# A change to a kernel

A Trainium2 kernel in raw Bass. Each change is traced through the code before it is run; then its result is given, and at the end why.

## The inputs

From the reference program:

~~~python
kernel_name = 'mk_adaln_d1_jaxref_r2_a8e631'
~~~

The reference program's inputs, by name, type and shape:

~~~text
L0_attn_x: float32 [2, 4096, 512]
L0_attn_time_maa_x: float32 [512]
L0_attn_time_maa_wkvrg: float32 [5, 512]
L0_attn_tm_w1: float32 [512, 160]
L0_attn_tm_w2: float32 [5, 32, 512]
L0_attn_time_decay: float32 [512]
L0_attn_td_w1: float32 [512, 64]
L0_attn_td_w2: float32 [64, 512]
L0_attn_time_faaaa: float32 [16, 32]
L0_attn_Wr: float32 [512, 512]
L0_attn_Wk: float32 [512, 512]
L0_attn_Wv: float32 [512, 512]
L0_attn_Wg: float32 [512, 512]
L0_attn_Wo: float32 [512, 512]
L0_attn_ln_w: float32 [512]
L0_attn_ln_b: float32 [512]
L0_ffn_w_gate: float32 [1408, 512]
L0_ffn_w_up: float32 [1408, 512]
L0_ffn_w_down: float32 [512, 1408]
L0_c: float32 [2, 512]
L0_wmod: float32 [512, 3072]
~~~

## The kernel

This version passes the check below. Parts that the changes do not touch are left out, as marked.

~~~python
from contextlib import ExitStack
import math
import concourse.bass as bass
from concourse import mybir
import numpy as np
F32 = mybir.dt.float32
F32R = mybir.dt.float32r
U8 = mybir.dt.uint8
U32 = mybir.dt.uint32
ALU = mybir.AluOpType
ACT = mybir.ActivationFunctionType
AX_X = mybir.AxisListType.X
HEADS = [slice(r, r + 32) for r in range(0, 128, 32)]
E_MAX = 1e30
P = 128
B, T, C = 2, 4096, 512
H, K = 16, 32
G = C // P
HG = P // K
A_RANK, D_RANK = 32, 64
NMIX = 5
TC = 128
# ... lines 23 to 32 left out
I_FF = 1408
NB = 16
# ... lines 35 to 48 left out
    def __init__(self, ctx, nc, name, per, step=1):
        self.sem = ctx.enter_context(nc.semaphore(name))
        self.per, self.step = per, step
    def at(self, chunk, k=None):
        return chunk * (self.per * self.step) + (self.per if k is None else k) * self.step
def after(eng, signal, chunk, k=None):
    value = signal.at(chunk, k)
    if not isinstance(value, int) or value > 0:
        eng.wait_ge(signal.sem, value)
# ... lines 58 to 73 left out
def gate_of(dve, row, psum, above, below, step):
    n = 0
    for b in range(B):
        dve.tensor_scalar(above[:, b * C:(b + 1) * C], psum[b][:], 0.0, None, ALU.is_ge).then_inc(step, 1)
        dve.tensor_scalar(below[:, b * C:(b + 1) * C], psum[b][:], 0.0, None, ALU.is_lt).then_inc(step, 1)
    dve.wait_ge(step, 2 * B)
    for b in range(B):
        a, z = above[:, b * C:(b + 1) * C], below[:, b * C:(b + 1) * C]
        dve.scalar_tensor_tensor(a, psum[b][:], 0.25, a, ALU.max, ALU.mult).then_inc(step, 1)
        dve.scalar_tensor_tensor(z, psum[b][:], -0.25, z, ALU.min, ALU.mult).then_inc(step, 1)
    dve.wait_ge(step, 4 * B)
    dve.tensor_tensor(row[:].rearrange("p b n -> p (b n)"), above, below, ALU.add).then_inc(step, 1)
def attention(nc, x1, x, maa_x, maa, tm_w1, tm_w2, decay, td_w1, td_w2, faaaa, Wr, Wk, Wv, Wg, Wo,
              ln_w, ln_b, c_in, wmod, ident_in, diag_in, pick_in, ni=NI):
    with ExitStack() as ctx:
        ctx.enter_context(nc.allow_non_contiguous_dma(reason="per-channel columns, a few hundred bytes each"))
        def sb(name, shape, dt=F32):
            return ctx.enter_context(nc.sbuf_tensor(name, shape, dt))
        def sig(name, per, step=1):
            return Signal(ctx, nc, name, per, step)
        banks = ctx.enter_context(nc.psum_tensor("banks", [P, 8, 512], F32))
        bank = [banks[:, i] for i in range(8)]
# ... lines 96 to 111 left out
        neg_half = sb("neg_half", [P, B * H])
# ... lines 113 to 117 left out
        sx, xxx = sb("sx", [P, G, B, TC]), sb("xxx", [P, G, B, TC])
# ... lines 119 to 163 left out
        with nc.Block() as blk:
            @blk.sync
            def _(sp):
                def load(dst, src):
                    sp.dma_start(dst, src).then_inc(loaded, 16)
                    n_loads[0] += 1
                sp.dma_start(kvar[:, 0:2].rearrange("p a g b t -> p (a g b t)").rearrange("p (g n) -> p g n", g=G),
                             wmod[:, 0:C].rearrange("(g p) n -> p g n", p=P)).then_inc(mod_loaded, 16)
                sp.dma_start(kvar[:, 2:4].rearrange("p a g b t -> p (a g b t)").rearrange("p (g n) -> p g n", g=G),
                             wmod[:, C:2 * C].rearrange("(g p) n -> p g n", p=P)).then_inc(mod_loaded, 16)
                sp.dma_start(rcol_flat[:, 0:G * C].rearrange("p (g n) -> p g n", g=G),
                             wmod[:, 2 * C:3 * C].rearrange("(g p) n -> p g n", p=P)).then_inc(mod_loaded, 16)
# ... lines 176 to 205 left out
            def _(dve):
# ... lines 207 to 222 left out
                nc.vector.tensor_reduce(wv_mean, wv_heads, AX_X, ALU.add).then_inc(set_step, 1)
# ... lines 224 to 257 left out
        hT_done = sig("hT_done", 2)
# ... lines 259 to 319 left out
        def pe_scores(pe, c, n):
# ... lines 321 to 326 left out
            for g in range(G):
                X = (g * B + b) * Q + q
                for d in HEADS:
                    nc.tensor.matmul(sc[d, g * NS:(g + 1) * NS], kvar[d, 0, g, b, 32 * q:32 * q + 32], rcol[d, X, 0:M1], start=True, stop=True)
            for g in range(G):
                X = (g * B + b) * Q + q
# ... lines 333 to 342 left out
        def pe_y(pe, c, n):
# ... lines 344 to 350 left out
            for g in range(G):
                X = (g * B + b) * Q + q
# ... lines 353 to 439 left out
        def pe_body(pe, i, do_p, do_w, do_f, more, more2):
# ... lines 441 to 466 left out
            if more:
# ... lines 468 to 471 left out
        def act_hT(act, i):
            after(act, xnT_done, i, 1)
            after(act, xf_done_v, i - 1)
            after(act, xf_done_p, i - 1)
            if not isinstance(i, int) or i > 0:
                nc.scalar.activation(hT[:, :, :, 0:1], hT[:, :, :, TC:TC + 1], ACT.Copy).then_inc(hT_shift.sem, 1)
                after(act, hT_shift, i - 1)
            for b in range(B):
                after(act, xnT_done, i, b + 1)
                for g in range(G):
                    last = nc.scalar.activation(hT[:, g, b, 1:], XT[b][:, g * P:(g + 1) * P], ACT.Identity,
                                                bias=col_sa[:, g, b:b + 1], scale=col_ca[:, g, b:b + 1])
                last.then_inc(hT_done.sem, 1)
# ... lines 485 to 490 left out
        def act_stack(act, i):
# ... lines 492 to 494 left out
            for j in range(NMIX):
                f = ORDER[j]
                src = slice(A_RANK * (f % 4), A_RANK * (f % 4 + 1))
                for part in range(4):
                    last = nc.scalar.activation(m_stack[A_RANK * part:A_RANK * (part + 1), j, :], m_part[part % 2][src, f // 4, :], ACT.Copy)
                last.then_inc(m_stacked.sem, 1)
        def act_yT(act, c, b):
            after(act, y_done, c, 4 * b + 4)
            after(act, yS_done, c - 1)
            nc.scalar.activation(yT[:, :, b, :], YB[:].rearrange("p (g t) -> p g t", g=G), ACT.Copy).then_inc(yT_done.sem, 1)
# ... lines 505 to 508 left out
        def act_affine(act, c):
            after(act, yn_done, c)
            for g in range(G):
                last = nc.scalar.activation(yn[:, g], yn[:, g], ACT.Identity, bias=col_lnb[:, g:g + 1], scale=col_lnw[:, g:g + 1])
            last.then_inc(aff_done.sem, 1)
        def act_xn(act, i):
            after(act, nmr_done, i)
            after(act, der, i - 2)
            for b in range(B):
                last = nc.scalar.activation(xn[:, b], x_tok[:, b], ACT.Identity, bias=nmr[:, b:b + 1], scale=rstd[:, b:b + 1])
            last.then_inc(xn_done.sem, 1)
        def act_w(act, i):
# ... lines 521 to 524 left out
            nc.scalar.activation(flat4(wT), flat4(wexp), ACT.Exp, scale=-1.0).then_inc(w_done.sem, 1)
        def act_fg(act, i):
# ... lines 527 to 529 left out
            nc.scalar.activation(F4[:, :, 1:2], w4[:, :, 0:1], ACT.Copy)
            nc.scalar.activation(G4[:, :, 2:3], w4[:, :, 3:4], ACT.Copy).then_inc(fg_done.sem, 1)
        def act_k(act, i, h):
            after(act, proj_done, i, h + 1)
            nc.scalar.activation(kvar[:, 0, 2 * h:2 * h + 2].rearrange("p g b t -> p (g b t)"), PROJ[h][:], ACT.Copy).then_inc(k_done.sem, 1)
        def act_r(act, i, h):
            after(act, proj_done, i, 2 + h + 1)
            nc.scalar.activation(rT[:, 2 * h:2 * h + 2].rearrange("p g b t -> p (g b t)"), PROJ[h][:], ACT.Copy).then_inc(r_done.sem, 1)
            x0 = 2 * h * B * Q
            nc.scalar.activation(rcol[:, x0:x0 + 2 * B * Q, S1:S2].rearrange("p x (j e) -> p x j e", e=3),
                                 PROJ[h][:].rearrange("p (x j e) -> p x j e", j=8, e=4)[:, :, :, 1:4], ACT.Copy)
            for g in (2 * h, 2 * h + 1):
                x0 = g * B * Q
                last = nc.scalar.activation(rcol[:, x0:x0 + B * Q, 0:32], PROJ[h][:, (g % 2) * BT:(g % 2 + 1) * BT].rearrange("p (x t) -> p x t", t=32),
                                            ACT.Copy, scale=col_u[:, g:g + 1])
            last.then_inc(ru_done.sem, 1)
        def act_m1(act, i):
            after(act, der, i, 12)
            nc.scalar.activation(rcol[:, :, M1:M2].rearrange("p x (h t) -> p x h t", h=2), rp.rearrange("p x (h t) -> p x h t", h=2)[:, :, :, 4:16],
                                 ACT.Copy).then_inc(m1_done.sem, 1)
        kx = lambda a: kvar[:, a].rearrange("p g b t -> p (g b t)").rearrange("p (x t) -> p x t", t=32)
        def act_k32(act, i):
            after(act, derk, i, 2)
            after(act, kT_done, i - 1)
            nc.scalar.activation(kx(3)[:, :, 16:32], kx(2)[:, :, 16:32], ACT.Copy).then_inc(k32_done.sem, 1)
        def act_gu(act, i, h):
# ... lines 556 to 558 left out
            nc.scalar.activation(part(gate), SMALL[:], ACT.Tanh, scale=0.5)
            nc.scalar.activation(part(gu), SMALL[:], ACT.Copy).then_inc(gu_done.sem, 1)
        def act_body(act, i, do_p, do_w, do_f, more, more2):
# ... lines 562 to 569 left out
            if more:
# ... lines 571 to 580 left out
            if more:
                act_hT(act, i + 1)
# ... lines 583 to 590 left out
            if more:
                act_m(act, i + 1)
            if more:
# ... lines 594 to 596 left out
        def pool_rstd(pool, i):
            after(pool, mv_done, i)
            nc.gpsimd.tensor_tensor(rstd[:], ve[:], neg_half[:, 0:B], ALU.pow).then_inc(rstd_done.sem, 1)
            after(pool, rstd_done, i)
            nc.gpsimd.tensor_tensor(nmr[:], negmu[:], rstd[:], ALU.mult).then_inc(nmr_done.sem, 1)
        def pool_body(pool, i, do_p, do_w, do_f, more, more2):
            c, f = i - 1, i - 2
            def mixadd(j):
                after(pool, mixed, i, j + 1)
                nc.gpsimd.tensor_tensor(xf[:, j % NXF].rearrange("p g b t -> p (g b) t"), xf[:, j % NXF].rearrange("p g b t -> p (g b) t"),
                                        hT[:, :, :, 1:].rearrange("p g b t -> p (g b) t"), ALU.add).then_inc(xf_done_p.sem, 1)
            if do_p:
                mixadd(1)
                if more:
# ... lines 611 to 614 left out
            if do_w:
                after(pool, var_done, c)
                nc.gpsimd.tensor_tensor(yrs[:], yvar[:], neg_half[:], ALU.pow).then_inc(yrs_done.sem, 1)
        def dve_ln(dve, i):
# ... lines 619 to 628 left out
            nc.vector.tensor_scalar(ve[:], mv[:, :, 1], EPS, None, ALU.add).then_inc(mv_done.sem, 1)
        def dve_sx(dve, i):
            after(dve, hT_done, i)
            h0 = hT[:, :, :, 0:TC].rearrange("p g b t -> p (g b) t")
            h1 = hT[:, :, :, 1:].rearrange("p g b t -> p (g b) t")
            nc.vector.tensor_tensor(sx[:].rearrange("p g b t -> p (g b) t"), h0, h1, ALU.subtract).then_inc(sx_done.sem, 1)
            after(dve, sx_done, i)
            after(dve, w_done, i - 1)
            for g in range(G):
                last = nc.vector.scalar_tensor_tensor(xxx[:, g], sx[:, g], col_maax[:, g:g + 1], hT[:, g, :, 1:], ALU.mult, ALU.add)
            last.then_inc(xxx_done.sem, 1)
        def dve_m(dve, i):
            after(dve, mf_done, i)
            nc.vector.tensor_tensor(m_part[1][:, 0], m_full[:, 0], m_hi[:, 0], ALU.subtract)
            nc.vector.tensor_tensor(m_part[1][0:A_RANK, 1], m_full[0:A_RANK, 1], m_hi[0:A_RANK, 1], ALU.subtract).then_inc(m_done.sem, 1)
        def dve_mix(dve, i, j):
# ... lines 645 to 649 left out
            for g in range(G):
                last = nc.vector.scalar_tensor_tensor(xf[:, j % NXF, g], PROJ[g // 2][:, (g % 2) * BT:(g % 2 + 1) * BT].rearrange("p (b t) -> p b t", b=B),
                                                      col_maa[:, ORDER[j], g:g + 1], sx[:, g], ALU.add, ALU.mult)
            last.then_inc(mixed.sem, 1)
            if j == 0:
                after(dve, mixed, i, 1)
                nc.vector.tensor_tensor(xf[:, 0].rearrange("p g b t -> p (g b) t"), xf[:, 0].rearrange("p g b t -> p (g b) t"),
                                        hT[:, :, :, 1:].rearrange("p g b t -> p (g b) t"), ALU.add).then_inc(xf_done_v.sem, 1)
# ... lines 658 to 661 left out
        def dve_der_w(dve, i):
# ... lines 663 to 672 left out
            tt(T4[:].unsqueeze(2), G4[:, :, 0:1], w4[:, :, 0:1], ALU.mult).then_inc(der.sem, 1)
# ... lines 674 to 683 left out
            tt(T16[:].rearrange("p x e -> p (x e)").unsqueeze(2), ST[:, :, 0:1], t4[:, :, 0:1], ALU.mult).then_inc(der.sem, 1)
            after(dve, der, i, 10)
            tt(T32[:].unsqueeze(2), T16[:, :, 0:1], T16[:, :, 1:2], ALU.mult).then_inc(der.sem, 1)
        def dve_der_k(dve, i):
# ... lines 688 to 693 left out
            tt(kv[:, 2].rearrange("p (x e) -> p x e", e=4), kv[:, 1].rearrange("p (x e) -> p x e", e=4),
               ST[:].rearrange("p x e -> p (x e)").unsqueeze(2).to_broadcast([P, NX * 8, 4]), ALU.mult).then_inc(derk.sem, 1)
            after(dve, derk, i, 2)
            tt(kx(3)[:, :, 0:16], kx(2)[:, :, 0:16], T16[:, :, 1:2].to_broadcast([P, NX, 16]), ALU.mult).then_inc(derk.sem, 1)
        def dve_der_r(dve, i, more):
# ... lines 699 to 703 left out
            if more:
# ... lines 705 to 708 left out
            tt(rcol[:, :, S3:M1].unsqueeze(3), s2[:, :, :, 1:2], w5[:, :, :, 1:2], ALU.mult)
            t8 = T4[:].rearrange("p (x j) -> p x j", j=8)
            for h in range(2):
                last = tt(rcol[:, :, M2 + 8 * h:M2 + 8 * h + 8].rearrange("p x (j e) -> p x j e", e=4),
                          rp[:, :, 16 * h + 8:16 * h + 16].rearrange("p x (j e) -> p x j e", e=4),
                          t8[:, :, 4 * h + 1:4 * h + 3].unsqueeze(3).to_broadcast([P, NX, 2, 4]), ALU.mult)
            pt = PT[:].rearrange("p (x h) j -> p x h j", h=2)
            after(dve, y_done, i - 1)
            tt(r32[:, :, 0:16].rearrange("p x (j e) -> p x j e", e=4), rp[:, :, 0:16].rearrange("p x (j e) -> p x j e", e=4),
               pt[:, :, 0].unsqueeze(3).to_broadcast([P, NX, 4, 4]), ALU.mult)
            tt(rcol[:, :, X0:SEND].rearrange("p x (j e) -> p x j e", e=4), rp[:, :, 16:32].rearrange("p x (j e) -> p x j e", e=4),
               pt[:, :, 1].unsqueeze(3).to_broadcast([P, NX, 4, 4]), ALU.mult).then_inc(der.sem, 1)
            after(dve, der, i, 14)
            tt(rcol[:, :, M3:X0].rearrange("p x (h e) -> p x h e", e=4), rcol[:, :, M2:M3].rearrange("p x (h j e) -> p x h j e", j=2, e=4)[:, :, :, 1],
               T4[:].rearrange("p (x h j) -> p x h j", h=2, j=4)[:, :, :, 1].unsqueeze(3).to_broadcast([P, NX, 2, 4]), ALU.mult).then_inc(der.sem, 1)
            tt(r32[:, :, 16:32], rcol[:, :, X0:SEND], T16[:, :, 0:1].to_broadcast([P, NX, 16]), ALU.mult).then_inc(der.sem, 1)
# ... lines 725 to 731 left out
        def dve_A(dve, c, n):
# ... lines 733 to 741 left out
            nc.vector.tensor_tensor(a, sc[:, :, 0:32], diag[:].unsqueeze(1).to_broadcast([P, G, 32]), ALU.mult).then_inc(A_step.sem, 1)
            xb = (b * Q + q)
            t32 = T32[:].rearrange("p (g x) -> p g x", g=G)[:, :, xb:xb + 1].to_broadcast([P, G, K])
# ... lines 745 to 749 left out
            step = [1]
            def copy(dst, src, mask, done=None):
                settled_then(dve, mod_used, A_step, c, A_STEPS * n + step[0])
                step[0] += 1
                nc.vector.copy_predicated(dst, mask, src).then_inc((done or A_step).sem, 1)
            def level(m, keep, lo, hi, done=None):
                k, w = m - keep, 32 // m
                src = (sc[:, :, lo:hi] if lo < M1 else scm[:, :, lo - M1:hi - M1]).rearrange("p g (r k) -> p g r k", k=k)
                mask = pick[:, lo - S1:hi - S1].rearrange("p (r k) -> p r k", k=k).unsqueeze(1).to_broadcast([P, G, w, k])
                copy(a.rearrange("p g (r m) -> p g r m", m=m)[:, :, :, keep:], src, mask, done)
# ... lines 760 to 765 left out
            nc.vector.tensor_tensor(state[:, b, (q + 1) % Q], s_tmp[:], SC[n % 2][:, G * NS:G * NS + G * K].rearrange("p (g v) -> p g v", g=G), ALU.add).then_inc(state_done.sem, 1)
            level(4, 2, S2, S3)
            level(4, 3, S3, M1, A_done)
            assert step[0] == A_STEPS + 1
# ... lines 770 to 772 left out
        def dve_var(dve, c):
            after(dve, ysq_done, c)
            nc.vector.tensor_reduce(yvar[:], flat4(yn).rearrange("p (x v) -> p x v", v=K), AX_X, ALU.add).then_inc(var_done.sem, 1)
            after(dve, var_done, c, 1)
            nc.vector.tensor_scalar(yvar[:], yvar[:], 1.0 / K, EPS, ALU.mult, ALU.add).then_inc(var_done.sem, 1)
        def dve_yn(dve, c):
            after(dve, yrs_done, c)
            nc.vector.tensor_tensor(yS[:], yS[:], yrs[:].unsqueeze(2).to_broadcast([P, NX, K]), ALU.mult).then_inc(ys_scaled.sem, 1)
# ... lines 781 to 786 left out
        def dve_g(dve, c):
            after(dve, gu_done, c)
            nc.vector.scalar_tensor_tensor(flat4(gate), flat4(gate), 1.0, flat4(gu), ALU.add, ALU.mult).then_inc(g_done.sem, 1)
        def dve_out(dve, f, b):
            after(dve, wo_done, f, b + 1)
            after(dve, xres_loaded, f)
            nc.vector.tensor_tensor(xres[:, b], SMALL[:], xres[:, b], ALU.add).then_inc(x1_done.sem, 1)
        def dve_body(dve, i, do_p, do_w, do_f, more, more2):
            c, f = i - 1, i - 2
            for n in range(8):
# ... lines 797 to 802 left out
                if n == 2 and more:
# ... lines 804 to 816 left out
            if more:
# ... lines 818 to 822 left out
            if do_p:
                dve_der_r(dve, i, more)
            if more:
# ... lines 826 to 832 left out
        def run(eng, body):
# ... lines 834 to 836 left out
            per = math.gcd(ni - 5, 9)
            with eng.Fori(0, (ni - 5) // per) as lap:
                for k in range(per):
                    body(eng, per * lap + (3 + k), True, True, True, True, True)
# ... lines 841 to 844 left out
        with nc.Block() as blk:
# ... lines 846 to 858 left out
            def _(act):
                act_xn(act, 0)
                act_hT(act, 0)
# ... lines 862 to 870 left out
                dve_ln(dve, 0)
                dve_sx(dve, 0)
                dve_m(dve, 0)
                run(dve, dve_body)
W_SLICES = [(0, 480), (480, 944), (944, 1408)]
KF = I_FF // P
# ... lines 877 to 882 stand in the diff
        ctx.enter_context(nc.allow_non_contiguous_dma(reason="per-channel columns, a few hundred bytes each"))
        def sb(name, shape, dt=F32, stack=ctx):
            return stack.enter_context(nc.sbuf_tensor(name, shape, dt))
        def sig(name, per, step=1):
            return Signal(ctx, nc, name, per, step)
        bank = [ctx.enter_context(nc.psum_tensor(f"fbank{i}", [P, 512], F32)) for i in range(8)]
        gT, uT = sb("gT", [P, 2, G, I_FF], F16), sb("uT", [P, 2, G, I_FF], F16)
        dT = sb("dT", [P, 2, KF, C], F16)
# ... lines 891 to 897 stand in the diff
            raw_g, raw_u, raw_d = ts("raw_g", [P, KF, C]), ts("raw_u", [P, KF, C]), ts("raw_d", [P, G, I_FF])
            nbw = KF * NBX
            sc, inv = ts("sc", [P, 3, nbw]), ts("inv", [P, 3, nbw])
            wmax, wall, wpow = ts("wmax", [P, 3]), ts("wall", [P, 3]), ts("wpow", [P, 3])
            qa, qb, qm = ts("qa", [P, 2, I_FF]), ts("qb", [P, 2, I_FF]), ts("qm", [P, 2, I_FF])
            hi, lo = ts("hi", [P, 2, I_FF], F16), ts("lo", [P, 2, I_FF], F16)
# ... lines 904 to 906 left out
            MOD_AT = (KF + 3, KF + 6, KF + 9)
            items = [(0, r) for r in range(KF)] + [(1, r) for r in range(KF)] + [(2, r) for r in range(G)]
# ... lines 909 to 922 left out
            with nc.Block() as blk:
                @blk.sync
                def _(sp):
# ... lines 926 to 931 left out
                    for m in range(3):
                        if m < 2:
                            sp.wait_ge(b_done.sem, KF)
                        else:
                            sp.wait_ge(modf_done.sem, 2)
                        sp.dma_start(mods[m % 2], wmod[:, (3 + m) * C:(4 + m) * C].rearrange("(g p) n -> p g n", p=P)).then_inc(mod_loaded[m].sem, 16)
                @blk.scalar
                def _(act):
# ... lines 940 to 942 left out
                    nc.scalar.activation(ident16[:], ident[:], ACT.Copy).then_inc(c_ready.sem, 1)
                    def high(n):
                        t = items[n][0]
                        w = I_FF if t == 2 else C
# ... lines 947 to 949 left out
                        nc.scalar.activation(hi[:, n % 2, 0:w], qb[:, n % 2, 0:w], ACT.Copy).then_inc(hi_done.sem, 1)
                    high(0)
                    for n, (t, r) in enumerate(items):
# ... lines 953 to 955 left out
                        for part in range(2):
                            ps = bank[4 + 2 * (n % 2) + part]
                            if t < 2:
                                dst = (gT, uT)[t][:, part, :, r * P:(r + 1) * P]
                                last = nc.scalar.activation(dst, ps[:, 0:G * P // 2].bitcast(F16).rearrange("p (g n) -> p g n", g=G), ACT.Copy)
                            else:
                                last = nc.scalar.activation(dT[:, part, 0:8, r * P:(r + 1) * P], ps[:].bitcast(F16).rearrange("p (g n) -> p g n", g=8), ACT.Copy)
                                last = nc.scalar.activation(dT[:, part, 8:KF, r * P:(r + 1) * P],
                                                            bank[part][:, 0:192].bitcast(F16).rearrange("p (g n) -> p g n", g=3), ACT.Copy)
                        last.then_inc(wT_used.sem, 1)
# ... lines 966 to 972 stand in the diff
                    def times_scale(n):
                        t, r = items[n]
                        w = I_FF if t == 2 else C
                        nb = w // NB
                        blocks = lambda ap: ap.rearrange("p (n k) -> p n k", k=NB)
                        pool.wait_ge(q_step.sem, q_step.at(n, 5))
                        if n >= 2:
                            pool.wait_ge(split_done.sem, n - 1)
                        nc.gpsimd.tensor_tensor(blocks(qb[:, n % 2, 0:w]), blocks(qa[:, n % 2, 0:w]),
                                                sc[:, t, r * nb:(r + 1) * nb].unsqueeze(2).to_broadcast([P, nb, NB]), ALU.mult).then_inc(b_done.sem, 1)
                    def split(n):
                        w = I_FF if items[n][0] == 2 else C
# ... lines 985 to 987 left out
                        nc.gpsimd.tensor_tensor(lo[:, n % 2, 0:w], qb[:, n % 2, 0:w], hi[:, n % 2, 0:w], ALU.subtract).then_inc(split_done.sem, 1)
# ... lines 989 to 994 left out
                def _(dve):
                    for t in range(3):
                        dve.wait_ge(raw_loaded[t].sem, 16)
                        flat = raws[t][:].rearrange("p a b -> p (a b)").rearrange("p (n k) -> p n k", k=NB)
                        nc.vector.tensor_reduce(sc[:, t], flat, AX_X, ALU.max, apply_absolute_value=True).then_inc(row_max.sem, 1)
# ... lines 1000 to 1002 left out
                    for t in range(3):
                        nc.vector.tensor_reduce(wmax[:, t:t + 1], sc[:, t], AX_X, ALU.max).then_inc(scaled.sem, 1)
                    nc.vector.reciprocal(inv[:], sc[:]).then_inc(scaled.sem, 1)
                    dve.wait_ge(all_max.sem, 1)
                    nc.vector.tensor_scalar(wpow[:].bitcast(U32), wall[:].bitcast(U32), 0x7F800000, None, ALU.bitwise_and).then_inc(scaled.sem, 1)
                    dve.wait_ge(scaled.sem, 5)
                    nc.vector.tensor_scalar(undo[:], wpow[:], 1.0 / HEAD, None, ALU.mult).then_inc(scaled.sem, 1)
                    dve.wait_ge(scaled.sem, 6)
                    nc.vector.reciprocal(wpow[:], undo[:]).then_inc(scaled.sem, 1)
# ... lines 1012 to 1016 left out
                    for n, (t, r) in enumerate(items):
                        w = I_FF if t == 2 else C
                        nb = w // NB
                        p = n % 2
                        blocks = lambda ap: ap.rearrange("p (n k) -> p n k", k=NB)
                        bc = lambda ap: ap[:, t, r * nb:(r + 1) * nb].unsqueeze(2).to_broadcast([P, nb, NB])
# ... lines 1023 to 1025 left out
                        nc.vector.tensor_tensor(blocks(a), blocks(raws[t][:, r]), bc(inv), ALU.mult).then_inc(q_step.sem, 1)
                        dve.wait_ge(q_step.sem, q_step.at(n, 1))
                        nc.vector.tensor_scalar(m.bitcast(U32), a.bitcast(U32), 0x7F800000, None, ALU.bitwise_and).then_inc(q_step.sem, 1)
                        dve.wait_ge(q_step.sem, q_step.at(n, 2))
                        nc.vector.tensor_scalar(m, m, 1.0, MAGIC, ALU.max, ALU.mult).then_inc(q_step.sem, 1)
                        dve.wait_ge(q_step.sem, q_step.at(n, 3))
                        nc.vector.tensor_tensor(a, a, m, ALU.add).then_inc(q_step.sem, 1)
                        dve.wait_ge(q_step.sem, q_step.at(n, 4))
                        nc.vector.tensor_tensor(a, a, m, ALU.subtract).then_inc(q_step.sem, 1)
                        if n == 1:
                            dve.wait_ge(c_ready.sem, 1)
                            for b in range(B):
                                last = nc.vector.tensor_copy(c_b[:, b], c_s[:, :, b:b + 1].to_broadcast([P, G, P]))
# ... lines 1039 to 1043 left out
                        if n == MOD_AT[1] + 3:
                            dve.wait_ge(modf_done.sem, 4)
                            for b in range(B):
                                nc.vector.tensor_scalar(row_cb[:, b], bank[2 + b][:], 1.0, None, ALU.add).then_inc(row_step.sem, 1)
# ... lines 1048 to 1052 left out
                def _(pe):
# ... lines 1054 to 1063 left out
                    for n, (t, r) in enumerate(items):
# ... lines 1065 to 1068 left out
                        elif n >= 2:
                            pe.wait_ge(wT_used.sem, n - 1)
                        for part, src in enumerate((hi, lo)):
                            for k in range(G if t < 2 else KF):
                                ps = bank[4 + 2 * p + part] if k < 8 else bank[part]
                                o = (k % 8) * P // 2
                                last = nc.tensor.transpose(ps[:, o:o + P // 2].bitcast(F16), src[:, p, k * P:(k + 1) * P], ident16[:])
# ... lines 1076 to 1079 left out
        TR = bank[4:6]
        DN = bank[6:8]
        xl = sb("xl", [P, 2, C])
        stats, mv, ve, rstd = sb("statsf", [P, 2, 6]), sb("mvf", [P, 2, 2]), sb("vef", [P, 2]), sb("rstdf", [P, 2])
        negmu, nmr = sb("negmuf", [P, 2]), sb("nmrf", [P, 2])
        hx, mx = sb("hx", [P, C]), sb("mx", [P, C])
        q16x, q16h = sb("q16x", [P, C], F16), sb("q16h", [P, I_FF], F16)
        sx, ix = sb("sxf", [P, 5, NBX]), sb("ixf", [P, NBX])
        sh, ih = sb("shf", [P, 5, NBH]), sb("ihf", [P, NBH])
        s16x, s16h = sb("s16x", [P, 2, NBX], F16), sb("s16h", [P, 2, NBH], F16)
        xp, hp = sb("xp", [P, 2, 4]), sb("hp", [P, 2, 4])
        xq = sb("xq", [P, 2, C], F16)
        hq = sb("hq", [P, 2, I_FF], F16)
        xqT = sb("xqT", [P, 2, 2, G, P], F16)
        hqT = sb("hqT", [P, 2, KF, P], F16)
        sil = sb("sil", [P, 2, 480])
        h = sb("h", [P, 2, I_FF])
        mh = sb("mh", [P, I_FF])
        xr, tmpo = sb("xr", [P, 2, C]), sb("tmpo", [P, C])
        und = sb("und", [P, 2, 3])
        xl_loaded = [sig(f"xl_loaded{u}", 1, 16) for u in range(2)]
        xr_loaded = [sig(f"xr_loaded{u}", 1, 16) for u in range(2)]
        out_stored = [sig(f"out_stored{u}", 1, 16) for u in range(2)]
        st_done, mv_done, ve_done = sig("st_donef", 1), sig("mv_donef", 1), sig("ve_donef", 1)
        rstd_done, nmr_done = sig("rstd_donef", 1), sig("nmr_donef", 1)
# ... lines 1105 to 1115 stand in the diff
        scaled_out, out_done = sig("scaled_out", 1), sig("out_donef", 1)
        def two_more(n):
# ... lines 1118 to 1155 stand in the diff
            k = [0]
            def link(ins):
                ins.then_inc(step.sem, 1)
                k[0] += 1
                after(dve, step, n, k[0])
            V = nc.vector
            link(V.tensor_reduce(s[:, 0], blocks(src), AX_X, ALU.max, apply_absolute_value=True))
            link(V.tensor_scalar(s[:, 1], s[:, 0], 1.0 / 6.0, 1e-12, ALU.mult, ALU.max))
# ... lines 1164 to 1194 stand in the diff
                b, ts_ = tile_of(j + 1, u)
                sp.dma_start(xl[:, u], x1[b, ts_, :]).then_inc(xl_loaded[u].sem, 16)
            if do_m:
                after(sp, out_stored[u], j - 1)
                b, ts_ = tile_of(j, u)
                sp.dma_start(xr[:, u], x1[b, ts_, :]).then_inc(xr_loaded[u].sem, 16)
            if do_out:
# ... lines 1202 to 1206 left out
            after(dve, xl_loaded[u], j)
            nc.vector.bn_stats(stats[:, u], xl[:, u]).then_inc(st_done.sem, 1)
        def dve_ln2(dve, u, n):
            settled_then(dve, all_max.sem, st_done, n)
            nc.vector.bn_aggr(mv[:, u], stats[:, u]).then_inc(mv_done.sem, 1)
            after(dve, mv_done, n)
            nc.vector.tensor_scalar(negmu[:, u:u + 1], mv[:, u, 0:1], -1.0, None, ALU.mult)
# ... lines 1214 to 1220 stand in the diff
            lo_, hi_ = W_SLICES[s]
            w = hi_ - lo_
            after(dve, sil_done, n, s + 1)
            pair = (3 * u + s) % 2
# ... lines 1225 to 1231 stand in the diff
            after(dve, ustep, n)
            after(dve, out_done, n - 1)
            nc.vector.scalar_tensor_tensor(tmpo[:], DN[u][:], hp[:, u, 3:4], row_gb[:, u], ALU.mult, ALU.mult).then_inc(scaled_out.sem, 1)
        ustep = sig("ustep", 1)
        def dve_body(dve, j, u, n, do_m, do_out, more):
            jn = j if u == 0 else j + 1
            if do_m:
                dve_h(dve, u, n, 0)
            if more:
                dve_xq(dve, jn, 1 - u, n + 1)
            if do_m:
# ... lines 1243 to 1246 left out
            if do_m:
                dve_h(dve, u, n, 2)
                dve_hq(dve, u, n)
            if do_out:
                dve_out(dve, j if u else j - 1, 1 - u, n - 1)
        def pool_x(pool, u, n):
            after(pool, ve_done, n)
            nc.gpsimd.tensor_tensor(rstd[:, u:u + 1], ve[:, u:u + 1], neg_half[:], ALU.pow).then_inc(rstd_done.sem, 1)
# ... lines 1255 to 1257 left out
            nc.gpsimd.tensor_tensor(hx[:], hx[:], row_cb[:, u], ALU.mult).then_inc(mod1.sem, 1)
            after(pool, mod1, n)
            nc.gpsimd.tensor_tensor(hx[:], hx[:], row_sb[:, u], ALU.add).then_inc(mod2.sem, 1)
        def pool_xlow(pool, n):
            low_part(pool, n, C, q16x, s16x, xq_done, xq, xlow_done, lambda: after(pool, xT_done, n - 1))
        def pool_body(pool, j, u, n, do_m, do_out, more):
            if more:
# ... lines 1265 to 1267 left out
            if do_m:
                low_part(pool, n, I_FF, q16h, s16h, hq_done, hq, hlow_done, lambda: after(pool, hT_done, n - 1))
            if do_out:
                v = 1 - u
                after(pool, xr_loaded[v], j if u else j - 1)
                after(pool, scaled_out, n - 1)
                nc.gpsimd.tensor_tensor(xr[:, v], xr[:, v], tmpo[:], ALU.add).then_inc(out_done.sem, 1)
        def act_ln(act, u, n):
# ... lines 1276 to 1299 stand in the diff
                    pair = (3 * u + s) % 2
                    after(act, gu_done, n, s + 1)
                    after(act, h_done, n if s >= 2 else n - 1, s - 1 if s >= 2 else s + 2)
# ... lines 1303 to 1343 stand in the diff
                    pair = (3 * u + s) % 2
                    w = hi_ - lo_
                    if s == 0:
                        after(pe, xT_used, n)
                    after(pe, h_done, n if s >= 2 else n - 1, s - 1 if s >= 2 else s + 2)
                    for t, W in ((0, gT), (1, uT)):
                        k = 0
                        for a, b_ in ((0, 0), (0, 1), (1, 0)):
                            for g in range(G):
                                last = nc.tensor.matmul(GU[2 * pair + t][:, 0:w], xqT[:, u, a, g, :], W[:, b_, g, lo_:hi_],
                                                        start=(k == 0), stop=(k == 3 * G - 1))
                                k += 1
# ... lines 1356 to 1379 stand in the diff
            nj = nt // 2
            if first:
                first(eng)
            body(eng, 0, 0, 0, True, False, True)
            body(eng, 0, 1, 1, True, True, nj > 1)
            if nj > 2:
                per = math.gcd(nj - 2, 5)
                with eng.Fori(0, (nj - 2) // per) as lap:
                    for k in range(per):
                        j = per * lap + (1 + k)
# ... lines 1390 to 1395 left out
        with nc.Block() as blk:
            @blk.sync
            def _(sp):
                for u in range(2):
                    sp.dma_start(xl[:, u], x1[u, 0:P, :]).then_inc(xl_loaded[u].sem, 16)
                def body(sp, j, u, n, do_m, do_out, more):
                    nj = nt // 2
                    last = isinstance(j, int) and j >= nj - 1
                    sp_body(sp, j, u, n, do_m, do_out, do_m and not last)
# ... lines 1405 to 1408 left out
            def _(pool):
                def first(pool):
# ... lines 1411 to 1413 left out
                run(pool, pool_body, first)
            @blk.vector
            def _(dve):
                def first(dve):
                    dve_ln(dve, 0, 0, 0)
                    dve_ln2(dve, 0, 0)
                    dve_xq(dve, 0, 0, 0)
                    dve_ln(dve, 0, 1, 1)
                    dve_ln2(dve, 1, 1)
                run(dve, dve_body, first)
            @blk.scalar
# ... lines 1425 to 1430 stand in the diff
            @blk.tensor
            def _(pe):
                run(pe, pe_body, lambda pe: pe_xT(pe, 0, 0))
def adaln_rwkv6_fp4_ffn(nc, x, maa_x, maa, tm_w1, tm_w2, decay, td_w1, td_w2, faaaa, Wr, Wk, Wv, Wg, Wo, ln_w, ln_b,
                        w_gate, w_up, w_down, c_in, wmod, ident_in, diag_in, pick_in, out):
    x1 = nc.dram_tensor("x_after_attention", [B, T, C], F32).ap()
# ... lines 1437 to 1442 left out
def kernel(**inputs):
# ... lines 1444 to 1452 left out
    args.append(nc.dram_tensor("out", (B, T, C), F32, kind="ExternalOutput").ap())
    adaln_rwkv6_fp4_ffn(nc, *args)
    return _run(nc, [arrays], core_ids=[0]).results[0]["out"]
~~~

## The check

Each version is built for the chip and then run in the instruction-level simulator with its race detector on. The run must end, and the outputs must be finite and agree with the reference within bounds. A version can fail by a data race, a semaphore race, a deadlock, NaN or inf, wrong values, a read of memory that it has not written, or a refusal by the build. The simulator fills memory that was never written with NaN and refuses most reads of bytes that still belong to an earlier tile.

## Change 1, to the kernel above

~~~diff
--- before.py
+++ after.py
@@ -877,6 +877,8 @@
 NBX, NBH = C // NB, I_FF // NB
 F16 = mybir.dt.float16
 MAGIC = 1.5 * 2.0 ** 22
+GRID_SCALE, GRID_SHIFT = 2.0 ** 22, -4.0
+GRID = 1.5 * GRID_SCALE
 HEAD = 256.0
 def feed_forward(nc, out, x1, w_gate, w_up, w_down, c_in, wmod, ident_in, nt=2 * NI):
     with ExitStack() as ctx:
@@ -891,7 +893,7 @@
         row_cb, row_sb, row_gb = sb("row_cb", [P, B, C]), sb("row_sb", [P, B, C]), sb("row_gb", [P, B, C])
         ident, ident16 = sb("ident_f", [P, P]), sb("ident16", [P, P], F16)
         undo = sb("undo", [P, 3])
-        neg_half, neg_magic = sb("neg_half_f", [P, 1]), sb("neg_magic", [P, 1])
+        neg_half, grid_shift = sb("neg_half_f", [P, 1]), sb("grid_shift", [P, 1])
         with ExitStack() as tmp:
             def ts(name, shape, dt=F32):
                 return sb(name, shape, dt, tmp)
@@ -966,7 +968,7 @@
                 @blk.gpsimd
                 def _(pool):
                     nc.gpsimd.memset(neg_half[:], -0.5)
-                    nc.gpsimd.memset(neg_magic[:], -MAGIC)
+                    nc.gpsimd.memset(grid_shift[:], GRID_SHIFT)
                     pool.wait_ge(scaled.sem, 3)
                     nc.gpsimd.partition_all_reduce(wall[:], wmax[:], P, bass.bass_isa.ReduceOp.max).then_inc(all_max.sem, 1)
                     pool.wait_ge(scaled.sem, 8)
@@ -1105,11 +1107,11 @@
         ln_done, mod1, mod2 = sig("ln_donef", 1), sig("mod1f", 1), sig("mod2f", 1)
         xstep, hstep = sig("xstep", 16), sig("hstep", 16)
         xq_done, hq_done = sig("xq_done", 1), sig("hq_done", 1)
-        H_STEPS = 12
-        relu_done = sig("relu_done", 1)
+        Q_STEPS, Q_SCALED = 12, 4
+        xgrid_done, hgrid_done = sig("xgrid_done", 1), sig("hgrid_done", 1)
         xlow_done, hlow_done = sig("xlow_done", 1), sig("hlow_done", 1)
         xT_done, xT_used = sig("xT_done", 1), sig("xT_used", 1)
-        hT_done, hT_used = sig("hTf_done", 3), sig("hTf_used", 3)
+        hT_done, hT_used = sig("hTf_done", 4), sig("hTf_used", 4)
         gu_done, sil_done, h_done = sig("gu_done", 3), sig("sil_done", 3), sig("h_done", 3)
         und_done = sig("und_done", 1)
         down_done = sig("down_done", 1)
@@ -1118,38 +1120,7 @@
             return not isinstance(n, int) or n + 2 < nt
         def tile_of(j, u):
             return u, bass.ts(j, P)
-        def quantise_h(dve, u, n):
-            src, m, s, pw = h[:, u], mh[:], sh, hp[:, u]
-            blocks = lambda ap: ap.rearrange("p (n k) -> p n k", k=NB)
-            bc = lambda ap: ap.unsqueeze(2).to_broadcast([P, NBH, NB])
-            k = [0]
-            def link(ins):
-                ins.then_inc(hstep.sem, 1)
-                k[0] += 1
-                after(dve, hstep, n, k[0])
-            V = nc.vector
-            link(V.tensor_reduce(s[:, 0], blocks(src), AX_X, ALU.max, apply_absolute_value=True))
-            link(V.tensor_scalar(s[:, 1], s[:, 0], 1.0 / 6.0, 1e-12, ALU.mult, ALU.max))
-            V.tensor_reduce(pw[:, 0:1], s[:, 1], AX_X, ALU.max)
-            link(V.reciprocal(ih[:], s[:, 1]))
-            link(V.tensor_tensor(blocks(src), blocks(src), bc(ih[:]), ALU.mult))
-            V.tensor_scalar(pw[:, 1:2].bitcast(U32), pw[:, 0:1].bitcast(U32), 0x7F800000, None, ALU.bitwise_and)
-            link(V.tensor_scalar(m.bitcast(U32), src.bitcast(U32), 0x7F800000, None, ALU.bitwise_and))
-            link(V.tensor_scalar(pw[:, 2:3], pw[:, 1:2], 1.0 / HEAD, None, ALU.mult))
-            link(V.reciprocal(pw[:, 3:4], pw[:, 2:3]))
-            link(V.tensor_scalar(s[:, 2], s[:, 1], pw[:, 3:4], -1.0, ALU.mult, ALU.mult))
-            link(V.scalar_tensor_tensor(s[:, 3], s[:, 2], 32769.0, s[:, 2], ALU.mult, ALU.subtract))
-            link(V.scalar_tensor_tensor(s[:, 4], s[:, 2], 32769.0, s[:, 3], ALU.mult, ALU.subtract))
-            after(dve, hlow_done, n - 1)
-            V.tensor_copy(s16h[:, 0], s[:, 4])
-            V.tensor_tensor(s16h[:, 1], s[:, 2], s[:, 4], ALU.subtract)
-            after(dve, relu_done, n)
-            link(V.scalar_tensor_tensor(src, m, MAGIC, src, ALU.add, ALU.add))
-            link(V.scalar_tensor_tensor(q16h[:], m, MAGIC, src, ALU.add, ALU.subtract))
-            after(dve, hT_done, n - 1)
-            V.tensor_tensor(blocks(hq[:, 0]), blocks(q16h[:]), bc(s16h[:, 0]), ALU.mult).then_inc(hq_done.sem, 1)
-            assert k[0] == H_STEPS
-        def quantise(dve, n, w, src, m, q, s, inv, s16, pw, step, dst, done, freed, q_free, scales=None):
+        def quantise(dve, n, w, src, m, q, s, inv, s16, pw, step, grid_done, dst, done, freed, q_free, scales=None):
             nb = w // NB
             blocks = lambda ap: ap.rearrange("p (n k) -> p n k", k=NB)
             bc = lambda ap: ap.unsqueeze(2).to_broadcast([P, nb, NB])
@@ -1164,31 +1135,30 @@
             V.tensor_reduce(pw[:, 0:1], s[:, 1], AX_X, ALU.max)
             link(V.reciprocal(inv[:], s[:, 1]))
             link(V.tensor_tensor(blocks(src), blocks(src), bc(inv[:]), ALU.mult))
-            V.tensor_scalar(pw[:, 1:2].bitcast(U32), pw[:, 0:1].bitcast(U32), 0x7F800000, None, ALU.bitwise_and)
-            link(V.tensor_scalar(m.bitcast(U32), src.bitcast(U32), 0x7F800000, None, ALU.bitwise_and))
-            V.tensor_scalar(pw[:, 2:3], pw[:, 1:2], 1.0 / HEAD, None, ALU.mult)
-            link(V.tensor_scalar(m, m, 1.0, MAGIC, ALU.max, ALU.mult))
-            V.reciprocal(pw[:, 3:4], pw[:, 2:3])
-            link(V.tensor_tensor(src, src, m, ALU.add))
-            V.tensor_scalar(s[:, 2], s[:, 1], pw[:, 3:4], None, ALU.mult)
+            link(V.tensor_scalar(pw[:, 1:2].bitcast(U32), pw[:, 0:1].bitcast(U32), 0x7F800000, None, ALU.bitwise_and))
+            link(V.tensor_scalar(pw[:, 2:3], pw[:, 1:2], 1.0 / HEAD, None, ALU.mult))
+            link(V.reciprocal(pw[:, 3:4], pw[:, 2:3]))
             if scales:
                 scales()
-            q_free()
-            link(V.tensor_tensor(q[:], src, m, ALU.subtract))
+            link(V.tensor_scalar(s[:, 2], s[:, 1], pw[:, 3:4], -1.0, ALU.mult, ALU.mult))
             link(V.scalar_tensor_tensor(s[:, 3], s[:, 2], 32769.0, s[:, 2], ALU.mult, ALU.subtract))
             link(V.scalar_tensor_tensor(s[:, 4], s[:, 2], 32769.0, s[:, 3], ALU.mult, ALU.subtract))
+            q_free()
             V.tensor_copy(s16[:, 0], s[:, 4])
-            link(V.tensor_tensor(s16[:, 1], s[:, 2], s[:, 4], ALU.subtract))
+            V.tensor_tensor(s16[:, 1], s[:, 2], s[:, 4], ALU.subtract)
+            after(dve, grid_done, n)
+            link(V.scalar_tensor_tensor(src, m, GRID, src, ALU.max, ALU.add))
+            link(V.scalar_tensor_tensor(q[:], m, GRID, src, ALU.max, ALU.subtract))
             freed()
             V.tensor_tensor(blocks(dst[:, 0]), blocks(q[:]), bc(s16[:, 0]), ALU.mult).then_inc(done.sem, 1)
-            assert k[0] == 11
+            assert k[0] == Q_STEPS
         def low_part(pool, n, w, q, s16, high, dst, done, freed):
             nb = w // NB
             blocks = lambda ap: ap.rearrange("p (n k) -> p n k", k=NB)
             freed()
             after(pool, high, n)
             nc.gpsimd.tensor_tensor(blocks(dst[:, 1]), blocks(q[:]), s16[:, 1].unsqueeze(2).to_broadcast([P, nb, NB]), ALU.mult).then_inc(done.sem, 1)
-        xstep.per, hstep.per = 11, H_STEPS
+        xstep.per, hstep.per = Q_STEPS, Q_STEPS
         def sp_body(sp, j, u, n, do_m, do_out, more):
             if more:
                 after(sp, ln_done, n)
@@ -1214,7 +1184,7 @@
             nc.vector.tensor_scalar(ve[:, u:u + 1], mv[:, u, 1:2], EPS, None, ALU.add).then_inc(ve_done.sem, 1)
         def dve_xq(dve, j, u, n):
             after(dve, mod2, n)
-            quantise(dve, n, C, hx[:], mx[:], q16x, sx, ix, s16x, xp[:, u], xstep, xq, xq_done, lambda: after(dve, xT_done, n - 1),
+            quantise(dve, n, C, hx[:], mx[:], q16x, sx, ix, s16x, xp[:, u], xstep, xgrid_done, xq, xq_done, lambda: after(dve, xT_done, n - 1),
                      lambda: after(dve, xlow_done, n - 1),
                      lambda: nc.vector.tensor_scalar(und[:, u, 0:2], undo[:, 0:2], xp[:, u, 2:3], None, ALU.mult).then_inc(und_done.sem, 1))
         def dve_h(dve, u, n, s):
@@ -1225,7 +1195,8 @@
             nc.vector.scalar_tensor_tensor(h[:, u, lo_:hi_], GU[2 * pair + 1][:, 0:w], und[:, u, 1:2], sil[:, pair, 0:w], ALU.mult, ALU.mult).then_inc(h_done.sem, 1)
         def dve_hq(dve, u, n):
             after(dve, h_done, n)
-            quantise_h(dve, u, n)
+            quantise(dve, n, I_FF, h[:, u], mh[:], q16h, sh, ih, s16h, hp[:, u], hstep, hgrid_done, hq, hq_done, lambda: after(dve, hT_done, n - 1),
+                     lambda: after(dve, hlow_done, n - 1))
         def dve_out(dve, j, u, n):
             after(dve, down_done, n)
             nc.vector.tensor_scalar(hp[:, u, 3:4], hp[:, u, 2:3], undo[:, 2:3], None, ALU.mult).then_inc(ustep.sem, 1)
@@ -1276,24 +1247,24 @@
             after(act, nmr_done, n)
             after(act, xstep, n - 1)
             nc.scalar.activation(hx[:], xl[:, u], ACT.Identity, bias=nmr[:, u:u + 1], scale=rstd[:, u:u + 1]).then_inc(ln_done.sem, 1)
-        def act_relu(act, n):
-            after(act, hstep, n, 5)
-            nc.scalar.activation(mh[:], mh[:], ACT.Relu, bias=neg_magic[:], scale=MAGIC).then_inc(relu_done.sem, 1)
+        def act_grid(act, n, step, src, m, done):
+            after(act, step, n, Q_SCALED)
+            nc.scalar.activation(m, src, ACT.Abs, bias=grid_shift[:], scale=GRID_SCALE).then_inc(done.sem, 1)
         def act_xT(act, u, n):
             after(act, xT_done, n)
             after(act, gu_done, n - 2)
             nc.scalar.activation(xqT[:, u].rearrange("p a g t -> p (a g t)"), TR[0][:].bitcast(F16), ACT.Copy).then_inc(xT_used.sem, 1)
-        def act_hT(act, m, half):
-            for t in ((0, 1), (2,))[half]:
-                after(act, hT_done, m, t + 1)
-                if t == 0:
-                    after(act, down_done, m - 1)
-                ps = TR[(1, 0, 1)[t]]
-                if t < 2:
-                    last = nc.scalar.activation(hqT[:, t, 0:8].rearrange("p k t -> p (k t)"), ps[:].bitcast(F16), ACT.Copy)
-                else:
-                    last = nc.scalar.activation(hqT[:, :, 8:KF], ps[:, 0:384].bitcast(F16).rearrange("p (a k t) -> p a k t", a=2, k=3), ACT.Copy)
-                last.then_inc(hT_used.sem, 1)
+        def act_hT(act, m, t):
+            after(act, hT_done, m, t + 1)
+            if t == 0:
+                after(act, down_done, m - 1)
+            if t < 2:
+                dst, src = hqT[:, 0, 4 * t:4 * t + 4], TR[1][:, 256 * t:256 * (t + 1)].bitcast(F16).rearrange("p (k t) -> p k t", k=4)
+            elif t == 2:
+                dst, src = hqT[:, 1, 0:8], TR[1][:].bitcast(F16).rearrange("p (k t) -> p k t", k=8)
+            else:
+                dst, src = hqT[:, :, 8:KF], TR[0][:, 0:384].bitcast(F16).rearrange("p (a k t) -> p a k t", a=2, k=3)
+            nc.scalar.activation(dst, src, ACT.Copy).then_inc(hT_used.sem, 1)
         def act_body(act, j, u, n, do_m, do_out, more):
             if do_m:
                 for s, (lo_, hi_) in enumerate(W_SLICES):
@@ -1303,41 +1274,45 @@
                     if s == 0:
                         after(act, und_done, n)
                     nc.scalar.activation(sil[:, pair, 0:hi_ - lo_], GU[2 * pair][:, 0:hi_ - lo_], ACT.Silu, scale=und[:, u, 0:1]).then_inc(sil_done.sem, 1)
+                    if s == 0 and more:
+                        act_grid(act, n + 1, xstep, hx[:], mx[:], xgrid_done)
             if do_out:
                 act_hT(act, n - 1, 0)
+                act_hT(act, n - 1, 1)
+            if more:
+                act_xT(act, 1 - u, n + 1)
+            if do_out:
+                act_hT(act, n - 1, 2)
             if two_more(n):
                 act_ln(act, u, n + 2)
             if do_out:
-                act_hT(act, n - 1, 1)
+                act_hT(act, n - 1, 3)
             if do_m:
-                act_relu(act, n)
-            if more:
-                act_xT(act, 1 - u, n + 1)
+                act_grid(act, n, hstep, h[:, u], mh[:], hgrid_done)
         def pe_xT(pe, u, n):
             after(pe, xq_done, n)
             after(pe, xlow_done, n)
-            after(pe, hT_used, n - 2, 2)
+            after(pe, hT_used, n - 2)
             for part in range(2):
                 for g in range(G):
                     o = (part * G + g) * P // 2
                     last = nc.tensor.transpose(TR[0][:, o:o + P // 2].bitcast(F16), xq[:, part, g * P:(g + 1) * P], ident16[:])
             last.then_inc(xT_done.sem, 1)
-        def pe_hT(pe, m, half, xT_before):
-            if half == 0:
+        def pe_hT(pe, m, t, xT_before):
+            if t == 0:
                 after(pe, hq_done, m)
+                after(pe, hT_used, m - 1, 3)
+            elif t == 2:
                 after(pe, hlow_done, m)
-            for t in ((0, 1), (2,))[half]:
-                if t == 0:
-                    after(pe, hT_used, m - 1)
-                elif t == 1:
-                    after(pe, xT_used, xT_before)
-                else:
-                    after(pe, hT_used, m, 1)
-                ps = TR[(1, 0, 1)[t]]
-                todo = [(t, k) for k in range(8)] if t < 2 else [(a, k) for a in range(2) for k in range(8, KF)]
-                for x_, (a, k) in enumerate(todo):
-                    last = nc.tensor.transpose(ps[:, x_ * P // 2:(x_ + 1) * P // 2].bitcast(F16), hq[:, a, k * P:(k + 1) * P], ident16[:])
-                last.then_inc(hT_done.sem, 1)
+                after(pe, hT_used, m, 2)
+            elif t == 3:
+                after(pe, xT_used, xT_before)
+            todo = ([(0, k) for k in range(4)], [(0, k) for k in range(4, 8)], [(1, k) for k in range(8)],
+                    [(a, k) for a in range(2) for k in range(8, KF)])[t]
+            ps, o = (TR[1], 256) if t == 1 else (TR[0] if t == 3 else TR[1], 0)
+            for x_, (a, k) in enumerate(todo):
+                last = nc.tensor.transpose(ps[:, o + x_ * P // 2:o + (x_ + 1) * P // 2].bitcast(F16), hq[:, a, k * P:(k + 1) * P], ident16[:])
+            last.then_inc(hT_done.sem, 1)
         def pe_body(pe, j, u, n, do_m, do_out, more):
             if do_m:
                 for s, (lo_, hi_) in enumerate(W_SLICES):
@@ -1356,24 +1331,28 @@
                     last.then_inc(gu_done.sem, 1)
             if do_out:
                 m = n - 1
-                pe_hT(pe, m, 0, n if do_m else m)
+                pe_hT(pe, m, 0, None)
+                pe_hT(pe, m, 1, None)
+                if more:
+                    pe_xT(pe, 1 - u, n + 1)
                 after(pe, scaled_out, m - 2)
-                k = 0
-                for kks in (range(8), range(8, KF)):
-                    if k:
-                        if more:
-                            pe_xT(pe, 1 - u, n + 1)
-                        after(pe, hT_used, m)
-                    for a, b_ in ((0, 0), (0, 1), (1, 0)):
-                        if k == 0:
-                            after(pe, hT_used, m, 1)
-                        elif k == 16:
-                            pe_hT(pe, m, 1, m)
-                            after(pe, hT_used, m, 2)
-                        for kk in kks:
-                            last = nc.tensor.matmul(DN[1 - u][:], hqT[:, a, kk, :], dT[:, b_, kk, :], start=(k == 0), stop=(k == 3 * KF - 1))
-                            k += 1
-                last.then_inc(down_done.sem, 1)
+                def down(ks, a, b_, first=False, end=False):
+                    for kk in ks:
+                        last = nc.tensor.matmul(DN[1 - u][:], hqT[:, a, kk, :], dT[:, b_, kk, :], start=(first and kk == 0), stop=(end and kk == KF - 1))
+                    return last
+                after(pe, hT_used, m, 1)
+                down(range(4), 0, 0, first=True)
+                after(pe, hT_used, m, 2)
+                down(range(4, 8), 0, 0)
+                pe_hT(pe, m, 2, None)
+                down(range(8), 0, 1)
+                pe_hT(pe, m, 3, n + 1 if more else (n if do_m else m))
+                after(pe, hT_used, m, 3)
+                down(range(8), 1, 0)
+                after(pe, hT_used, m)
+                down(range(8, KF), 0, 0)
+                down(range(8, KF), 0, 1)
+                down(range(8, KF), 1, 0, end=True).then_inc(down_done.sem, 1)
             elif more:
                 pe_xT(pe, 1 - u, n + 1)
         def run(eng, body, first=None):
@@ -1425,6 +1404,7 @@
             def _(act):
                 def first(act):
                     act_ln(act, 0, 0)
+                    act_grid(act, 0, xstep, hx[:], mx[:], xgrid_done)
                     act_xT(act, 0, 0)
                     act_ln(act, 1, 1)
                 run(act, act_body, first)
~~~

### Trace

1. Hunks in order.
 - Constants: GRID_SCALE 2^22, GRID_SHIFT -4.0, GRID 1.5·2^22.
 - Buffer `neg_magic` becomes `grid_shift` [P,1], and its Pool memset changes with it.
 - Signals: `H_STEPS`/`relu_done` become `Q_STEPS, Q_SCALED = 12, 4` with `xgrid_done` and `hgrid_done`; `hT_done`/`hT_used` go from 3 to 4 per tile.
 - `quantise_h` is removed; `quantise` serves both hx/mx/q16x and h/mh/q16h, and takes its grid from ScalarE.
 - `xstep.per, hstep.per` become 12, 12; `dve_xq` and `dve_hq` pass the new arguments.
 - `act_relu` becomes `act_grid`; `act_hT` works in four parts on TR[1] halves, TR[1] and TR[0].
 - `act_body` order changes; `pe_xT`'s wait becomes `after(pe, hT_used, n - 2)`; `pe_hT` works in four parts; the down projection in `pe_body` is reordered.
 - ScalarE's `first` gains `act_grid(act, 0, ...)`.

2. Do the link counts match? Links in `quantise`: s0 (1), s1 (2), inv (3), src·inv (4), pw1 (5), pw2 (6), pw3 (7), s2 (8), s3 (9), s4 (10), src+grid (11), q (12). `assert k[0] == Q_STEPS` holds, and step 4 is the product that `act_grid` waits for through `Q_SCALED`. Counts agree.

3. Is the arithmetic equivalent? `act_grid` gives m = |src·2^22 - 4|; DVE then forms max(m, GRID)+src, then max(m, GRID) minus that sum, which is -round(src).
 - Below about 1.5, GRID has ulp 0.5. From 2 to 4, m lies in [2^23, 2^24) with ulp 1. From 4 to 6 the ulp is 2.
 - Edge +2: m = 2^23-4 and the sum is 2^23-2, giving 2. Edge -4: m = 2^24+4 and the sum is 2^24, giving -4. The shift keeps m and the sum compatible on both signs.
 - Tie +5: m/2 = 5·2^21-2 is even, so 5 goes to 4, as with the old grid.
 - q is negated, and s2 carries `-1.0`, so the products keep their sign. The values agree.

4. Operands of `act_grid`: a [P,1] bias from `grid_shift`, which Pool's memset writes in the earlier block, an immediate scale, and SBUF in and out. The Trainium skill's ScalarE page lists abs among the filler functions in every table set, so Abs adds no table switch. Legal as far as the lines show.

5. Is mx/hx ordered? ScalarE reads hx after xstep step 4 of tile n. DVE overwrites hx at step 11, after `after(dve, grid_done, n)`. The next grid write to mx waits for the next tile's step 4, which DVE reaches only after waiting on its own step 12. `act_ln` waits for all 12 steps before it rewrites hx. For s16 and q, `q_free()` now stands before `V.tensor_copy(s16[:, 0], s[:, 4])`, so the low part of the previous tile has finished reading both. These orders hold.

6. `act_hT` and `pe_hT` on TR[1]. `pe_hT(m,0)` writes TR[1][0:256] and increments hT_done; `pe_hT(m,1)` writes TR[1][256:512] with no wait between. `act_hT(m,0)` reads columns 0 to 255 once hT_done reaches 4m+1, while PE may still be writing the other half. The bytes are disjoint, but it is the same bank and the same quadrants. The PSUM page says that two engines in one bank × quadrant at once collide even at disjoint columns. Nothing orders this pair, so a bank conflict is possible here, depending on whether ScalarE starts before PE's four short transposes end.

7. Now `pe_xT`. Call site in `pe_body`: `pe_hT(pe, m, 0, None)`, `pe_hT(pe, m, 1, None)`, then `if more: pe_xT(pe, 1 - u, n + 1)`, with m = n-1. Inside, `after(pe, hT_used, n - 2)` has parameter n+1, so its chunk is (n+1)-2 = n-1 = m. Which parts of m does it ask for? With k omitted, `at` gives chunk·(per·step) + per·step, that is 4m+4: all four parts of the tile being transposed in this same body.

8. First trips.
 - `first`: pe_xT(0), value -2·4+4 = -4, no wait.
 - Body n=0: do_out False, so `elif more` runs pe_xT(1), value -4+4 = 0, no wait.
 - Body n=1: the call is `body(eng, 0, 1, 1, True, True, nj > 1)`. The default nt is 2·NI, and `if nj > 2` feeds the steady loop; with T = 4096 and P = 128 there are 32 tiles per batch row, so more is True. m = 0. PE runs gate/up of tile 1, then pe_hT(0,0) (waits hq_done of tile 0; hT_used at(-1,3) is -4+3, no wait), then pe_hT(0,1). hT_done is 2. Then pe_xT(2) waits hT_used ≥ 0·4+4 = 4.

9. Can hT_used reach 4 there? Its increments come only from `act_hT`, one per part.
 - ScalarE in body 1 runs act_hT(0,0) and act_hT(0,1), so hT_used = 2.
 - Next comes `act_xT(act, 1 - u, n + 1)`, waiting for xT_done of tile 2, which pe_xT(2) increments only after its own wait.
 - Even past that, act_hT(0,2) needs hT_done ≥ 3 from pe_hT(0,2), which stands after pe_xT(2) and `down(range(4, 8), 0, 0)` on PE's queue.
 - PE's queue cannot pass the wait; the Trainium skill's TensorE page lets only LDWEIGHTS be pulled ahead, and MATMULs stay in order.
 PE waits for hT_used 4, ScalarE waits for xT_done of tile 2, and neither can move. The cycle closes with hT_used at 2.

10. Did the removed order allow it? Before, the wait was `after(pe, hT_used, n - 2, 2)`: two parts of tile m, both already issued when pe_xT ran between the down-projection groups. The change made it a full count and moved the call ahead of parts 2 and 3. Hence the wait names work that follows it on the same engine.

11. Could another engine break it? DVE and Pool do not increment hT_used. A middle trip with n = 10 asks for 4·9+4 = 40 with at most 38 available; the last body has more False and skips the call, but body 1 is never left.

12. Other orders, briefly. `act_grid(n+1)` after the first Silu needs DVE's xq step 4, which follows `dve_h(dve, u, n, 0)`, served by that Silu. dve_hq waits for hgrid_done at the end of ScalarE's body and for hT_done of n-1. Neither adds a cycle of its own. The left-out lines of pool_body do not bear on step 9.

13. Weighing: the deadlock of steps 7 to 9 is certain on every schedule at the second tile. The bank overlap of step 6 occurs in the same body slightly earlier, but depends on timing and on whether disjoint bytes of a bank are reported. The forecast is that the run stops with PE waiting on hT_used and ScalarE on xT_done; a PSUM conflict report is the main alternative.

Verdict before the run: it deadlocks (chance of passing: 3 in 100).

### Result

The version failed with a data race.

~~~text
PsumBankConflict: PSUM bank conflict (core 0): Activation READ(fbank5) and the earlier PE WRITE(fbank5) both use PSUM bank 5, partitions 0-31, and nothing orders them: the earlier instruction is PE instruction #28784 and engine Activation is only synchronized with PE instructions through #28780.
Prior Instruction I-27270 :  PE Matmult out=[dt.float16@fbank5_set+896:[[1024, 128], [1, 128]]] in=[dt.float16@ident16_set:[[128, 128], [1, 128]], dt.float16@hq_set+896:[[2816, 128], [1, 128]]] start_tensor_calc=True stop_tensor_calc=True is_transpose=True tile_size=(128, 128) tile_position=(0, 0)  update:S[hTf_done]++1
Current Instruction I-26360 : ACT Activation wait:S[hTf_done]>=1 out=[dt.float16@hqT_set:[[2816, 128], [1, 512]]] in=[dt.float16@fbank5_set:[[1024, 128], [1, 512]], 0, 1, 0] func=ActivationFunctionType.Copy  update:S[hTf_used]++1
~~~

## Trying a fix

Step 6 found this: Activation's fbank5 read waits hTf_done>=1, covering PE only through #28780, while part 1's transpose #28784 writes that bank. Part 0's copy must await both halves; a shared bank permits no overlap. Steps 7 to 9's deadlock also needs tile n - 3.

~~~diff
--- before.py
+++ after.py
@@ -1256,5 +1256,5 @@
             nc.scalar.activation(xqT[:, u].rearrange("p a g t -> p (a g t)"), TR[0][:].bitcast(F16), ACT.Copy).then_inc(xT_used.sem, 1)
         def act_hT(act, m, t):
-            after(act, hT_done, m, t + 1)
+            after(act, hT_done, m, max(t + 1, 2))
             if t == 0:
                 after(act, down_done, m - 1)
@@ -1293,5 +1293,5 @@
             after(pe, xq_done, n)
             after(pe, xlow_done, n)
-            after(pe, hT_used, n - 2)
+            after(pe, hT_used, n - 3)
             for part in range(2):
                 for g in range(G):
~~~

ScalarE now reads fbank5 only after both halves are written, and part 2 already waits for both copies. For pe_xT(n + 1) the new chunk is m - 1, whose part 3 last used TR[0]; the first tiles are covered by the xT_used wait before gate/up. Both waits name work already issued, so no cycle appears. The remaining risk lies in left-out Pool and DVE lines and in values never yet compared. Chance of passing: 83 in 100.

The patched version passed the check.

The run confirms that with both waits changed the check passes; the patched version was not run on a chip. The bank wait cures the race, giving up the overlap of part 0's copy with part 1's transposes. "Part 0's copy must await both halves" is too strong: `after(pe, hT_used, m, 1)` before part 1 would also order the pair. Neither hunk was run alone, so `n - 3` is not proven separately. That the deadlock "also needs tile n - 3" is too strong as well: `after(pe, hT_used, n - 2, 2)` would ask for 4m+2, which ScalarE's first two copies give before `act_xT`.

## Why change 1 failed

The deciding rule is in the PSUM page and the message: bank and quadrant count, not bytes. In the kernel before the change, parts 0 and 1 used different banks, and part 2 returned to TR[1] only after `after(pe, hT_used, m, 1)`. On a chip (not run) harm is possible: the Trainium skill's PSUM page says a TensorE write overlapping a ScalarE read in one bank × quadrant, even at disjoint columns, raises `PSUM_COLLISION`, and colliding reads mostly get wrong data.

The trace in hindsight. Step 6 found the exact pair; a collision on a chip does depend on timing, as that step says, but the report of the check does not. Step 13 then ranked it below the wait in `pe_xT` because that one is "certain on every schedule"; its forecast of a stop, and the verdict of a deadlock, were false. The checker asks whether anything orders the two accesses, and step 6 had itself written "Nothing orders this pair".

The order of events was also printed. `act_hT(act, n - 1, 0)` stands before `act_xT(act, 1 - u, n + 1)`, and part 1 stands before `pe_xT` on PE, so each of the two conflicting accesses comes before the stall of its own engine.

The deadlock of steps 7 to 9 follows from the code (not run): `after(pe, hT_used, n - 2)` with n + 1 asks for 4m+4 when only 4m+2 can have come. The patched version does not have it; `n - 3` asks for 4m.

To carry over. When a change lets two engines access the same bank and quadrant of PSUM, as with halves that PE fills in turn while ScalarE reads, check that something orders the two accesses, even at disjoint columns. Treat an unordered pair as a failure that can be reported before a later deadlock.
